# A change to a kernel

A Trainium2 kernel in Tile for eight cores. Each change is traced through the code before it is run; then its result is given, and at the end why.

## The reference

~~~python
import numpy as np
import jax
import jax.numpy as jnp
def _softmax(x, axis=-1):
    return jax.nn.softmax(x, axis=axis)
def _gelu(x):
    return jax.nn.gelu(x, approximate=True)
def _silu(x):
    return jax.nn.silu(x)
def _sigmoid(x):
    return jax.nn.sigmoid(x)
def _layernorm(x, axis=-1, eps=1e-5):
    m = jnp.mean(x, axis=axis, keepdims=True)
    v = jnp.var(x, axis=axis, keepdims=True)
    return (x - m) / jnp.sqrt(v + eps)
def _scatter_add(tgt, idx, src, axis=0):
    return tgt.at[idx].add(src)
def _segment_sum(src, seg, n):
    return jax.ops.segment_sum(src, seg, n)
kernel_name = 'mk_rec_standalone_d1_rec_724ae1'
def setup_float32(seed: int = 0):
    np.random.seed(seed)
    _w = jnp.asarray
    def _rec_inputs():
        import jax
        import jax.numpy as jnp
        _rk = jax.random.key(0)
        r_feature_emb = 7.22013e-05 + 1.00017 * jax.random.normal(jax.random.fold_in(_rk, 1), (4096, 32, 64), jnp.float32)
        return r_feature_emb
    r_feature_emb = _rec_inputs()
    def _L0_rec_setup():
        import jax, jax.numpy as jnp
        import numpy as np
        from itertools import combinations
        NUM_FIELDS = 32
        EMBED = 64
        PAIRS = np.array(list(combinations(range(NUM_FIELDS), 2)), dtype=np.int32)
        key = jax.random.key(0)
        k1, k2 = jax.random.split(key)
        feature_emb = jax.random.normal(k1, (4096, NUM_FIELDS, EMBED), dtype=jnp.float32)
        W = jax.random.normal(k2, (PAIRS.shape[0], EMBED, EMBED), dtype=jnp.float32) * (1.0 / np.sqrt(EMBED))
        return {'feature_emb': feature_emb, 'W': W}
    _L0_rec_all = _L0_rec_setup()
    _L0_rec_in = {k: v for k, v in _L0_rec_all.items() if k in ('W', )}
    del _L0_rec_all
    return {
        "r_feature_emb": r_feature_emb,
        "L0_rec_W": _L0_rec_in["W"],
    }
def reference_float32(r_feature_emb, L0_rec_W):
    import jax
    import jax.numpy as jnp
    def _L0_rec_ref(feature_emb, W):
        import jax, jax.numpy as jnp
        import numpy as np
        from itertools import combinations
        NUM_FIELDS = 32
        EMBED = 64
        PAIRS = np.array(list(combinations(range(NUM_FIELDS), 2)), dtype=np.int32)
        idx_i = jnp.asarray(PAIRS[:, 0])
        idx_j = jnp.asarray(PAIRS[:, 1])
        v_i = feature_emb[:, idx_i, :]
        v_j = feature_emb[:, idx_j, :]
        proj = jnp.einsum('bpe,pfe->bpf', v_i, W)
        return proj * v_j
    y = _L0_rec_ref(r_feature_emb, L0_rec_W)
    return y
_drawn_inputs = setup_float32
def setup_float32(seed=0):
    import zlib
    import numpy as np
    out = dict(_drawn_inputs(seed))
    spreads = {}
    factors = {}
    for name, (base, spread) in spreads.items():
        noise = np.random.default_rng([zlib.crc32(name.encode()), seed]).standard_normal(out[name].shape)
        drawn = base * np.exp(spread * noise) if base else spread * noise
        out[name] = jnp.asarray(drawn.astype(out[name].dtype))
    for name, factor in factors.items():
        out[name] = (out[name] * factor).astype(out[name].dtype)
    return out
def setup_inputs():
    return {k: jnp.asarray(v).astype(jnp.bfloat16) for k, v in setup_float32(0).items()}
def reference(**inputs):
    out = reference_float32(**{k: v.astype(jnp.float32) for k, v in inputs.items()})
    return jax.tree.map(lambda v: v.astype(jnp.bfloat16), out)
~~~

## The kernel

This version passes the check below.

~~~python
from contextlib import ExitStack
from concourse import bass, mybir
from concourse.libnrt import PhysicalAddress, get_dma_mask_from_physical, logical_to_physical_core_id
from concourse.masks import make_identity
NF = 32
E = 64
NP = 496
CP = 32
SUB = 8
HEAD = 2 * SUB
NEAR = HEAD + 1
NT = 4
NB = 4
LAG = 2
GROUPS = [list(range(8))]
ARRIVAL = [(1, 2), (4, 5, 6), (3, 7)]
STEADY = [(1, 2), (4, 5, 6, 3, 7)]
OPENING = 2
LENDER = 4
BORROWERS = (0, 1)
BF = mybir.dt.bfloat16
F32 = mybir.dt.float32
ENG = mybir.EngineType
OFF = [i * (NF - 1) - i * (i - 1) // 2 for i in range(NF)]
def input_shard_spec():
    return {"r_feature_emb": (("core_a", "core_b", "hbm"), None, None)}
def segments(p0, p1):
    out = []
    for i in range(NF - 1):
        lo, hi = max(p0, OFF[i]), min(p1, OFF[i] + NF - 1 - i)
        if lo < hi:
            out.append((i, lo, hi, i + 1 + lo - OFF[i]))
    return out
def chip_cores(arm):
    me = arm.logical % 8
    return me, [logical_to_physical_core_id(arm.logical - me + r, arm.node_id_4) for r in range(8)]
def kernel(tc, ins, outs):
    nc = tc.nc
    x = ins["r_feature_emb"].rearrange("(t b) f e -> t b (f e)", b=128)
    w = ins["L0_rec_W"].rearrange("p f e -> (p f) e")
    out = outs[0].rearrange("(k t b) p f -> k t b (p f)", b=128, t=NT)
    chunks = [(0, HEAD)] + [(p, p + CP) for p in range(HEAD, NP, CP)]
    rounds = [(c, t) for c in range(len(chunks)) for t in range(NT)]
    with (
        tc.sbuf_pool(name="const", bufs=1) as const,
        tc.sbuf_pool(name="wt", bufs=2) as wt_pool,
        tc.sbuf_pool(name="xt", bufs=4) as xt_pool,
        tc.sbuf_pool(name="stage", bufs=6) as st_pool,
        tc.sbuf_pool(name="slots", bufs=1) as sl_pool,
        tc.psum_pool(name="pt", bufs=2) as pt_pool,
        tc.psum_pool(name="pm", bufs=3) as pm_pool,
        tc.manual_schedule(engines={ENG.SP, ENG.PE, ENG.Activation, ENG.DVE, ENG.Pool}),
        ExitStack() as stack,
    ):
        slots = [[None] + [sl_pool.tile([128, CP * E], BF, name=f"slot{b}_{p}") for p in range(1, 8)] for b in range(NB)]
        wns = [const.tile([128, (b - a) // SUB, 4, E], BF, name=f"wn{a}") for a, b in chunks]
        cc = stack.enter_context(
            tc.collective(
                replica_groups=GROUPS,
                shared_outs=[s[:] for sl in slots for s in sl[1:]] + [wn[:] for wn in wns[1:]],
                sems=3 + 2 + NB + OPENING * len(ARRIVAL) + (NB - OPENING) * len(STEADY),
                alternate_barrier_sems=True,
            )
        )
        books, done, credit, pool = cc.sems[:3], cc.sems[3:5], cc.sems[5 : 5 + NB], cc.sems[5 + NB :]
        landed = [[pool.pop() for _ in (ARRIVAL if b < OPENING else STEADY)] for b in range(NB)]
        def arrivals(rnd):
            return ARRIVAL if rnd < OPENING else STEADY
        warm = const.tile([128, 1], BF, name="warm")
        nc.vector.memset(warm[:], 0.0)
        nc.scalar.copy(warm[:], warm[:])
        ident = const.tile([128, 128], BF, name="ident")
        make_identity(nc, ident[:])
        xs = [const.tile([128, NEAR * E], BF, name=f"x{t}") for t in range(NT)]
        far = const.tile([128, NT, (NF - NEAR) * E], BF, name="far")
        near = NEAR * E
        first = (SUB + 1) * E
        def load_w(c, **kw):
            p0, p1 = chunks[c]
            src = w[p0 * E : p1 * E, :].rearrange("(u q s) e -> q u (s e)", q=128, s=4)
            nc.sync.dma_start(out=wns[c][:].rearrange("q u s e -> q u (s e)"), in_=src, **kw)
        def load_x(t, a, b, **kw):
            nc.sync.dma_start(out=xs[t][:, a:b], in_=x[t][:, a:b], **kw)
        def load_far(**kw):
            nc.sync.dma_start(out=far[:], in_=x[:, :, near:].rearrange("t b c -> b t c"), **kw)
        def field(t, i, n=1):
            src, lo = (xs[t][:], i) if i < NEAR else (far[:, t, :], i - NEAR)
            return src[:, lo * E : (lo + n) * E]
        load_w(0)
        load_x(0, 0, first)
        load_x(0, first, near)
        for t in range(1, NT):
            load_x(t, 0, near)
        pid = nc.sync.partition_id()
        root = pid == 0
        peer = pid != 0
        reader = pid > BORROWERS[-1]
        load_w(1, cond=reader)
        load_far(cond=root)
        def flip_w(c, wt, u, m, copies):
            ps = pt_pool.tile([E, 8, 128], BF, name="ps")
            for k in range(m):
                for s in range(4):
                    nc.tensor.transpose(ps[:, 4 * k + s, :], wns[c][:, u + k, s, :], ident[:])
            for k in range(m):
                copies[k](
                    wt[:, (u + k) * 512 : (u + k + 1) * 512].rearrange("e (q s) -> e q s", s=4),
                    ps[:, 4 * k : 4 * k + 4, :].rearrange("e s q -> e q s"),
                )
        def flip_x(c, t, copy):
            fields = [i for i, *_ in segments(*chunks[c])]
            ps = pt_pool.tile([E, 8, 128], BF, name="ps")
            xt = xt_pool.tile([E, 8, 128], BF, name="xt")
            for k, i in enumerate(fields):
                nc.tensor.transpose(ps[:, k, :], field(t, i), ident[:])
            copy(xt[:, : len(fields), :], ps[:, : len(fields), :])
            return xt, fields[0]
        def project(c, xt, i0, wt, pm, h, b):
            p0, p1 = chunks[c]
            for i, lo, hi, j in segments(b, b + SUB):
                nc.tensor.matmul(
                    pm[:, (lo - h) * E : (hi - h) * E],
                    xt[:, i - i0, :],
                    wt[:, (lo - p0) * E : (hi - p0) * E],
                    start=True,
                    stop=True,
                )
        def scale(c, t, st, pm, h, a, b):
            p0, p1 = chunks[c]
            for i, lo, hi, j in segments(a, b):
                cut = min(max(lo + NEAR - j, lo), hi)
                for u, v in ((lo, cut), (cut, hi)):
                    if u < v:
                        nc.vector.tensor_mul(
                            st[:, (u - p0) * E : (v - p0) * E],
                            pm[:, (u - h) * E : (v - h) * E],
                            field(t, j + u - lo, v - u),
                        )
        def store(k, c, t, src, a, b):
            p0, p1 = chunks[c]
            nc.sync.dma_start(
                out=out[k, t][:, a * E : b * E], in_=src[:, (a - p0) * E : (b - p0) * E], cond=root
            )
        stages = []
        def loan(rnd):
            c = rnd // 2 if rnd else 1
            return (c, LENDER) if rnd == 0 or rnd % 2 == 0 and 2 <= c < len(chunks) else (None, None)
        def settle(rnd):
            lent, lender = loan(rnd)
            for arm in tc.SwitchCoreId([ENG.Pool], n=128):
                me, phys = chip_cores(arm)
                if me:
                    used = [stages[rnd][:]]
                    n = get_dma_mask_from_physical(arm.pa.phys, phys[0]).bit_count()
                    if me == lender:
                        used.append(wns[lent][:])
                        n += sum(get_dma_mask_from_physical(arm.pa.phys, phys[q]).bit_count() for q in BORROWERS)
                    cc.wait_inc(done[rnd % 2], n, acquire_for_writing=used, block_collective=True)
                elif rnd >= NB:
                    cc.wait_inc(done[rnd % 2], 7, block_collective=True)
        def exchange(rnd):
            c, t = rounds[rnd]
            p0, p1 = chunks[c]
            cols = (p1 - p0) * E
            buf = rnd % NB
            sl = slots[buf]
            st = stages[rnd]
            lent, lender = loan(rnd)
            for arm in tc.SwitchCoreId([ENG.Pool], n=128):
                me, phys = chip_cores(arm)
                def path(r):
                    to = PhysicalAddress.from_phys(phys[r], node_id=arm.node_id_4)
                    return to, get_dma_mask_from_physical(arm.pa.phys, phys[r])
                to, mask = path(0 if me else 1)
                late = 1 if rnd == 2 else loan(rnd - 1)[0] if rnd > 2 else None
                if me in BORROWERS[1:] and late:
                    n = get_dma_mask_from_physical(phys[LENDER], phys[me]).bit_count()
                    cc.wait_inc(books[late % 3], n, acquire=[wns[late][:]], block_collective=True)
                if me:
                    (group,) = [g for g, who in enumerate(arrivals(rnd)) if me in who]
                    if rnd >= NB:
                        cc.wait_inc(credit[buf], 1, block_collective=True)
                    cc.remote_dma(
                        sl[me][:, :cols],
                        st[:, :cols],
                        remote_sem=landed[buf][group],
                        local_sem=done[rnd % 2],
                        dma_engine_mask=mask,
                        pid=to.pnc,
                        routing_id=to.rid,
                    )
                    if me == lender:
                        for q in BORROWERS:
                            to, mask = path(q)
                            cc.remote_dma(
                                wns[lent][:],
                                wns[lent][:],
                                remote_sem=books[lent % 3] if q else landed[buf][group],
                                local_sem=done[rnd % 2],
                                dma_engine_mask=mask,
                                pid=to.pnc,
                                routing_id=to.rid,
                            )
                else:
                    if rnd >= NB:
                        signals, free = [], 0xFFFF
                        for p in range(1, 8):
                            to, mask = path(p)
                            bit = mask & free & -(mask & free)
                            free &= ~bit
                            signals.append(
                                bass.RemoteDMATransfer(
                                    srcs=[],
                                    dsts=[bass.Dst(None, rid=to.rid, pnc=to.pnc, write_sem=credit[buf].sem)],
                                    dma_engine_mask=bit,
                                )
                            )
                        nc.gpsimd.clobber_nop([nc.gpsimd.lower_ap(s[:]) for s in sl[1:]])
                        cc.remote_dma_fused(signals, local_sem=done[rnd % 2])
                    elif rnd == 0:
                        cc.wait_entry_barrier(synchronizes=[])
                    for g, who in enumerate(arrivals(rnd)):
                        n = sum(
                            get_dma_mask_from_physical(phys[p], phys[0]).bit_count() * (2 if p == lender else 1)
                            for p in who
                        )
                        got = [sl[p][:] for p in who] + ([wns[lent][:]] if lender in who else [])
                        cc.wait_inc(landed[buf][g], n, acquire=got)
        def drain(rnd, who):
            c, t = rounds[rnd]
            for p in who:
                store(p, c, t, slots[rnd % NB][p], *chunks[c])
        near_peers, side_peers, far_peers = ARRIVAL
        order = {1: [(0, near_peers)], 3: [(0, side_peers), (0, far_peers)] + [(1, who) for who in ARRIVAL]}
        for k in range(LAG, len(rounds)):
            order.setdefault(min(k + LAG, len(rounds) - 1), []).extend((k, who) for who in arrivals(k))
        wt = None
        pieces = [0, 1, *range(len(rounds) - 6, len(rounds))]
        for rnd, (c, t) in enumerate(rounds):
            p0, p1 = chunks[c]
            n = (p1 - p0) // SUB
            if rnd == 0:
                wt = wt_pool.tile([E, CP * E], BF, name="wt")
                flip_w(c, wt, 0, 1, [nc.scalar.copy])
                flips = [flip_x(c, t, nc.vector.tensor_copy)]
                flip_w(c, wt, 1, 1, [nc.vector.tensor_copy])
            elif t == 0:
                wt = wt_pool.tile([E, CP * E], BF, name="wt")
                for u in range(0, n, 2):
                    flip_w(c, wt, u, 2, [nc.scalar.copy] * 2)
            if 0 < rnd < len(rounds) - 1:
                flips.append(flip_x(*rounds[rnd + 1], nc.scalar.copy))
            xt, i0 = flips[rnd]
            st = st_pool.tile([128, CP * E], BF, name="st")
            stages.append(st)
            step = 2 * SUB if c else SUB
            for h in range(p0, p1, step):
                pm = pm_pool.tile([128, 2 * SUB * E], F32, name="pm")
                for b in range(h, h + step, SUB):
                    project(c, xt, i0, wt, pm, h, b)
                if rnd == 0 and h == p0:
                    flips.append(flip_x(*rounds[1], nc.scalar.copy))
                scale(c, t, st, pm, h, h, h + step)
                if rnd in pieces:
                    store(0, c, t, st, h, h + step)
            if rnd not in pieces:
                store(0, c, t, st, p0, p1)
            if rnd >= 2:
                settle(rnd - 2)
            exchange(rnd)
            if rnd == 2:
                load_far(cond=peer)
            if 2 <= rnd - 1 < len(chunks):
                load_w(rnd - 1, cond=reader)
            for k, who in order.get(rnd, ()):
                drain(k, who)
        for k in range(len(rounds) - 2, len(rounds)):
            settle(k)
~~~

## The check

Each version is built for the chip and then run in the instruction-level simulator with its race detector on. The run must end, and the outputs must be finite and agree with the reference within bounds. A version can fail by a data race, a semaphore race, a deadlock, NaN or inf, wrong values, a read of memory that it has not written, or a refusal by the build. The simulator fills memory that was never written with NaN and refuses most reads of bytes that still belong to an earlier tile. Tile gives a tile its slot at its first write; tiles of one tag take their slots in the order in which the code first writes them, while other ready work may be reordered; a deadlock over slots is found when the kernel is built. The race detector takes semaphore waits and drains, with what follows from them, as order. Queue order serves between TensorE's matmuls and transposes, except in the row-tile case below; on another engine it does not order a compute instruction's write after an earlier compute instruction's read, whatever the distance. It also counts as data races, when nothing orders them, two engines on one PSUM bank and 32-partition quadrant, reads included; two matmuls from different row tiles of one tiling mode into one bank and quadrant; and two Pool instructions in which different Q7 cores both read or both write the same 16 partitions, the cores being counted from each operand's start partition. A wait on an engine's compute instruction covers its earlier compute instructions. Most reads of SBUF or PSUM bytes last written under another tensor's name are refused, padding included.

## Change 1, to the kernel above

~~~diff
--- before.py
+++ after.py
@@ -10,8 +10,8 @@
 HEAD = 2 * SUB
 NEAR = HEAD + 1
 NT = 4
-NB = 4
-LAG = 2
+NB = 2
+LAG = 1
 GROUPS = [list(range(8))]
 ARRIVAL = [(1, 2), (4, 5, 6), (3, 7)]
 STEADY = [(1, 2), (4, 5, 6, 3, 7)]
~~~

### Trace

1. The diff has one hunk and two constants.
 - `NB = 4` becomes 2. It touches the slot tensors (`for b in range(NB)`), the `sems=` count, the `credit` and `landed` lists, `buf = rnd % NB`, each `rnd >= NB` branch and the slot index in `drain`.
 - `LAG = 2` becomes 1. It touches only the `order` loop: its start `range(LAG, ...)` and its key `min(k + LAG, ...)`. The literal `order` entries for keys 1 and 3 are unchanged.

2. Does the semaphore carving still add up? `sems` is 3 + 2 + 2 + 2·3 + 0·2 = 13. `books` takes [0:3], `done` [3:5], `credit` [5:7], and `pool` holds 6. `landed` pops 3 for b = 0 and 3 for b = 1, since both are below `OPENING`. Steady rounds index groups 0 and 1 only, so every index exists. Space falls by 14 slots of 32·64·2 = 4096 bytes per partition, so it cannot run out here.

3. Do credits and `done` balance? In round 2 a peer runs `cc.wait_inc(credit[buf], 1...)` with buf 0. Core 0 meets the same `rnd >= NB` and sends seven single-bit signals, adding to its `done[0]`. `settle(2)`, run in trip 4, has `elif rnd >= NB` and waits 7. Round 3 does the same with `done[1]` and `credit[1]`. `settle(0)` and `settle(1)` skip core 0, which sent nothing then. The counts agree.

4. Can increments of two rounds meet one `landed` wait? Round 2 reuses `landed[0]`. A peer sends only after its credit, and core 0 issues that in `exchange(2)`, after its Pool queue has passed the `landed[0]` waits of `exchange(0)`. Round 4 follows round 2 the same way. For the lender, the doubled count occurs only when `loan` returns 4, matching the added transfer. No mixing appears.

5. Is there a cycle? For middle k, `drain(k)` is written in trip k+1, and the clobber for round k+2 comes in trip k+2, so `clobber_nop` on `sl[1:]` waits only for work written earlier. Peers need just the credit. Core 0's SP stores wait on Pool waits already written. The last two rounds both drain in the last trip, after `exchange(123 + 4)`-style indices end: `chunks` is 1 + 15 = 16, rounds are 64, the last index is 63, and `min(63 + 1, 63)` gives 63. No later credit follows. No cycle is found.

6. What does `order` hold now? The literals are 1: (0, near) and 3: (0, side), (0, far), then (1, each of `ARRIVAL`). The loop now starts at k = 1: key 2 gets (1, each of `ARRIVAL`), key 3 additionally gets (2, `STEADY`), key 4 gets (3, `STEADY`). So round 1 is drained twice, and round 0's side and far peers are drained in trip 3.

7. Are round 0's bytes still in the slot in trip 3? `drain` reads `slots[rnd % NB][p]`, so `drain(0, (4,5,6))` reads `slots[0][4..6]`. In trip 2, before that, core 0's `exchange(2)` clobbers `slots[0]`, sends credits, and ends with `cc.wait_inc(landed[buf][g], n, acquire=got)` for buf 0. Peers 3 to 7 have by then written round 2, that is c = 0, t = 2, into the same 1024 columns. No store for those peers' round 0 was written before trip 2. Their t = 0 data is lost, and `out[p, 0]` for p = 3..7, pairs 0 to 15, receives t = 2 products.

8. Does the second drain of round 1 also harm? In trip 2 it stores the right data. In trip 3, after `exchange(3)` has refilled `slots[1]` with c = 0, t = 3, `drain(1, ...)` stores that into `out[p, 1]` for all seven peers. Both stores hit the same DRAM rows; Tile tracks write-after-write by its access history, so the later wrong one is placed second. If nothing ordered the two stores, a DRAM race would appear instead.

9. Could step 7 be caught as a stale or unordered read? The slot reads come after the acquire of round 2 under the same tensor names, with 1024 columns written, and the clobber in trip 4 waits for them. The bytes are initialised and finite, so neither a NaN nor a refused read arises.

10. Weighing: the overwritten round 0 data is certain on every schedule, because the credit for round 2 precedes the drain in program order and the acquire makes the read follow the new data. The products of different batch blocks differ wholly, far past any tolerance. The forecast is finite wrong values, with a race on the doubled output store the lesser possibility.

Verdict before the run: it gives wrong values (chance of passing: 3 in 100).

### Result

The version gave wrong values.

~~~text
AssertionError: relative error 1.553598e-01 > 2e-2
assert 0.15535984527645724 < 0.02
~~~

## Trying a fix

Steps 6 to 8 found it. The relative error 0.1554, over the limit 2e-2, fits `out[p, 0]` and `out[p, 1]` stored from refilled slots. `NB = 2` requires round 0 drained by trip 1, and `LAG = 1` already drains round 1 in trip 2; the literals do neither.

~~~diff
--- before.py
+++ after.py
@@ -231,6 +231,5 @@
             for p in who:
                 store(p, c, t, slots[rnd % NB][p], *chunks[c])
-        near_peers, side_peers, far_peers = ARRIVAL
-        order = {1: [(0, near_peers)], 3: [(0, side_peers), (0, far_peers)] + [(1, who) for who in ARRIVAL]}
+        order = {1: [(0, who) for who in ARRIVAL]}
         for k in range(LAG, len(rounds)):
             order.setdefault(min(k + LAG, len(rounds) - 1), []).extend((k, who) for who in arrivals(k))
~~~

Every round k is now drained once, one trip later or in trip 63, before the clobber of round k + 2 on the same slot. Credits therefore follow all stores of the old data. Semaphore and space totals stay. The new risk is core 0's SP queue waiting in trip 1 for peers 3 to 7, but their round 0 sends need no credit and nothing written later on that queue, so a deadlock is unlikely. Chance of passing: 90 in 100.

The patched version passed the check.

The run confirms that draining rounds 0 and 1 once, before reuse, suffices for the check; it was not run on a chip. The patch cures the fault and keeps both constants. Given up is the delay of round 0's side and far stores, now ahead of core 0's trip 2 stores on SP. "the literals do neither" is too strong: key 1 already drained `(0, near_peers)`, and key 3 stored round 1 a second time.

## Why change 1 failed

The store of a receive slot must be written before the clobber and the credits that let the slot be refilled, and so before the acquire of the refilling round. An acquire makes every later written read wait for the new bytes, so a late `drain` is ordered and finite but wrong. `NB = 4` had put reuse at rounds 4 and 5, after the key 3 entries, and the loop had started at 2. The code decides this, and a chip would store the same wrong blocks.

The trace in hindsight. Steps 6 to 8 decided it and hold: the order table, round 0's overwritten slots and round 1's second store. Step 4 is false in "after its Pool queue has passed the `landed[0]` waits": that `wait_inc` lacks `block_collective=True`, so it executes nothing and holds no engine. `clobber_nop`, a later write of the acquired slots, waits for the count instead, so the close stands. Step 5 is false likewise in "SP stores wait on Pool waits": they wait for the acquire's count directly. Its "`exchange(123 + 4)`-style indices" is wrong; the last index is 63. Its "Peers need just the credit" is too narrow: the `done` wait in `settle` and, on core 1, the `books` wait have `block_collective=True` and hold later sends too, though both wait only for sends of earlier rounds. On step 8's doubt, no race was reported. If the error is a ratio of L2 norms, twelve replaced blocks of 32, times 16 of 496 pairs, give about sqrt(2 · 0.0121) = 0.1555, and round 0's five alone about 0.100, so the wrong second store of round 1 likely landed last.

To carry over. When a ring of receive buffers is made shorter, check every hand-written drain entry, not only the loop, against the trip that refills its slot, and check that no round is drained twice.
